# Attention probabilities: part of the chunk transposes moved from TensorE to DMA transposes on the sync queue

A Trainium2 kernel in raw Bass, reviewed for correctness before it was run.

## The reference

~~~python
import numpy as np
import jax
import jax.numpy as jnp
def _softmax(x, axis=-1):
    return jax.nn.softmax(x, axis=axis)
def _gelu(x):
    return jax.nn.gelu(x, approximate=True)
def _silu(x):
    return jax.nn.silu(x)
def _sigmoid(x):
    return jax.nn.sigmoid(x)
def _layernorm(x, axis=-1, eps=1e-05):
    m = jnp.mean(x, axis=axis, keepdims=True)
    v = jnp.var(x, axis=axis, keepdims=True)
    return (x - m) / jnp.sqrt(v + eps)
def _scatter_add(tgt, idx, src, axis=0):
    return tgt.at[idx].add(src)
def _segment_sum(src, seg, n):
    return jax.ops.segment_sum(src, seg, n)
kernel_name = 'mk_recurrent_d1_jaxref_r4_7fabcd'
def setup_inputs(seed: int=0):
    np.random.seed(seed)
    _w = jnp.asarray
    def _L0_attn_setup():
        import jax, jax.numpy as jnp
        import numpy as np
        B, S, D = (4, 512, 256)
        SCALE = 1.0 / np.sqrt(D)
        key = jax.random.key(seed)
        k1, k2, k3 = jax.random.split(key, 3)
        x = jax.random.normal(k1, (B, S, D), dtype=jnp.float32)
        bound = 1.0 / np.sqrt(D)
        W_qk = jax.random.uniform(k2, (D, D), minval=-bound, maxval=bound, dtype=jnp.float32)
        W_v = jax.random.uniform(k3, (D, D), minval=-bound, maxval=bound, dtype=jnp.float32)
        alibi_slope = jnp.full((1,), 0.5, dtype=jnp.float32)
        return {'x': x, 'W_qk': W_qk, 'W_v': W_v, 'alibi_slope': alibi_slope}
    _L0_attn_in = _L0_attn_setup()
    def _L0_ffn_setup():
        import math
        import jax, jax.numpy as jnp
        import numpy as np
        B, S, D, F, E = (8, 512, 256, 1024, 8)
        CAPACITY_FACTOR = 1.0
        key = jax.random.key(seed)
        k1, k2, k3, k4 = jax.random.split(key, 4)
        x = jax.random.normal(k1, (B, S, D), dtype=jnp.float32)
        Wr = jax.random.normal(k2, (D, E), dtype=jnp.float32) * (1.0 / math.sqrt(D))
        W1 = jax.random.normal(k3, (E, D, F), dtype=jnp.float32) * (1.0 / math.sqrt(D))
        W2 = jax.random.normal(k4, (E, F, D), dtype=jnp.float32) * (1.0 / math.sqrt(F))
        return {'x': x, 'Wr': Wr, 'W1': W1, 'W2': W2}
    _L0_ffn_in = _L0_ffn_setup()
    _d = {'L0_attn_x': _L0_attn_in['x'], 'L0_attn_W_qk': _L0_attn_in['W_qk'], 'L0_attn_W_v': _L0_attn_in['W_v'], 'L0_attn_alibi_slope': _L0_attn_in['alibi_slope'], 'L0_ffn_Wr': _L0_ffn_in['Wr'], 'L0_ffn_W1': _L0_ffn_in['W1'], 'L0_ffn_W2': _L0_ffn_in['W2']}
    _x0 = _d['L0_attn_x']
    _d['L0_attn_x'] = jax.random.normal(jax.random.fold_in(jax.random.key(seed), 1), (2, 2048, 256), dtype=_x0.dtype)
    del _x0
    return _d
def reference(L0_attn_x, L0_attn_W_qk, L0_attn_W_v, L0_attn_alibi_slope, L0_ffn_Wr, L0_ffn_W1, L0_ffn_W2):
    def _L0_attn_ref(x, W_qk, W_v, alibi_slope):
        import jax, jax.numpy as jnp
        import numpy as np
        B, S, D = (4, 512, 256)
        SCALE = 1.0 / np.sqrt(D)
        seq_len = x.shape[1]
        scores = jnp.einsum('bqe,bke->bqk', x @ W_qk, x) * SCALE
        kpos = jnp.arange(seq_len, dtype=x.dtype)[None, :]
        qpos = jnp.arange(seq_len, dtype=x.dtype)[:, None]
        scores = scores + (kpos - qpos) * alibi_slope[0]
        causal = qpos >= kpos
        scores = jnp.where(causal, scores, -jnp.inf)
        attn = jax.nn.softmax(scores, axis=-1)
        v = x @ W_v.T
        return jnp.einsum('bqk,bkd->bqd', attn, v)
    def _L0_ffn_ref(x, Wr, W1, W2):
        import math
        import jax, jax.numpy as jnp
        import numpy as np
        B, S, D, F, E = (8, 512, 256, 1024, 8)
        CAPACITY_FACTOR = 1.0
        b, s, d = x.shape
        t = b * s
        cap = max(math.ceil(t * CAPACITY_FACTOR / E), 1)
        xf = x.reshape(t, d)
        probs = jax.nn.softmax(xf.astype(jnp.float32) @ Wr, axis=-1)
        eidx = jnp.argmax(probs, axis=-1)
        p_tok = jnp.take_along_axis(probs, eidx[:, None], axis=1)[:, 0]
        onehot = jax.nn.one_hot(eidx, E, dtype=jnp.int32)
        rank_all = jnp.cumsum(onehot, axis=0) - onehot
        rank = jnp.take_along_axis(rank_all, eidx[:, None], axis=1)[:, 0]
        keep = rank < cap
        slot = jnp.where(keep, rank, cap)
        dispatch = jnp.zeros((E, cap + 1), dtype=jnp.int32).at[eidx, slot].set(jnp.arange(t, dtype=jnp.int32))
        valid = jnp.zeros((E, cap + 1), dtype=bool).at[eidx, slot].set(keep)
        dispatch = dispatch[:, :cap]
        valid = valid[:, :cap]
        xe = xf[dispatch]
        h = jnp.maximum(jnp.einsum('ecd,edf->ecf', xe, W1), 0.0)
        ye = jnp.einsum('ecf,efd->ecd', h, W2)
        pe = p_tok[dispatch]
        ye = ye * (pe * valid.astype(ye.dtype))[:, :, None]
        y = jnp.zeros((t, d), dtype=x.dtype).at[dispatch.reshape(-1)].add(ye.reshape(E * cap, d).astype(x.dtype))
        return y.reshape(b, s, d)
    x = L0_attn_x
    xn = _layernorm(x, axis=-1)
    s = _L0_attn_ref(xn, L0_attn_W_qk, L0_attn_W_v, L0_attn_alibi_slope)
    g = _silu(_L0_ffn_ref(xn, L0_ffn_Wr, L0_ffn_W1, L0_ffn_W2))
    x = x + s * g
    return x
_drawn_inputs = setup_inputs
def setup_inputs(seed=0):
    import zlib
    import numpy as np
    out = dict(_drawn_inputs(seed))
    spreads = {}
    factors = {'L0_attn_W_qk': 3.262}
    for name, (base, spread) in spreads.items():
        noise = np.random.default_rng([zlib.crc32(name.encode()), seed]).standard_normal(out[name].shape)
        drawn = base * np.exp(spread * noise) if base else spread * noise
        out[name] = jnp.asarray(drawn.astype(out[name].dtype))
    for name, factor in factors.items():
        out[name] = (out[name] * factor).astype(out[name].dtype)
    return out
~~~

## The kernel before

This version passed the check below.

Parts that the change does not touch are left out, as marked.

~~~python
from contextlib import ExitStack
import concourse.bass as bass
from concourse import mybir
P = 128
B, S, D = 2, 2048, 256
E, F = 8, 1024
T = B * S
CAP = T // E
KD = D // P
NT = S // P
TILES = B * NT
GT = 4
GTOK = GT * P
NG = NT // GT
GROUPS = B * NG
NF = F // P
SJ = CAP // P
ROW = D + 8
PCOL, TCOL = 0, 1
NOWHERE = float(1 << 20)
PIECE = 512
WCOLS = KD * F
PIECES = WCOLS // PIECE
X_UP = 2.0 ** 2
ACC_DOWN = 2.0 ** -8 / X_UP
W_TOP = 14
E_TOP = 4
UNDO = 2.0 ** 8
SM_SCALE = 2.0 ** -4
P_UP = 2.0 ** 14
VCOLS = D + 2
EPS = 1e-5
HALVED = 6
PICK, SPLIT, QRY, VAL = -2, -1, 0, KD
RANK = HALVED
UNITS = HALVED + 1
LATE = GROUPS - 1
REST = TILES - GT
HB = 4
NX = 3
LEAD = 2
SPLIT_AT = {1: (0, 1), 2: (2,), 3: (3,), 4: (4,), 5: (5,), 6: (6, 7)}
MAX_AT = {2: (0, 1), 3: (2, 3), 4: (4, 5), 5: (6, 7)}
# ... lines 44 to 47 left out
ALU = mybir.AluOpType
ACT = mybir.ActivationFunctionType
AX = mybir.AxisListType
def chunks(t):
    return t % NT // GT + 1 if 0 <= t < TILES else 0
def chunk_no(t, c):
    return sum(chunks(k) for k in range(t)) + c
def chunk_blocks(t, c):
    return GT if c < chunks(t) - 1 else t % GT + 1
def key_slot(b, g):
# ... lines 58 to 62 left out
def layer_kernel(nc, x, w_qk, w_v, slope, w_r, w_e, out, slots, rows, tops, gates):
    with ExitStack() as ctx:
        def sb(name, shape, dt=F32):
            return ctx.enter_context(nc.sbuf_tensor(name, shape, dt))
        def sem(name):
            return ctx.enter_context(nc.semaphore(name))
# ... lines 69 to 121 left out
        kmax = sb("kmax", [P, GT])
        chosen = sb("chosen", [P, GT, E], F16)
        counts = sb("counts", [P, GT + 1, E])
        place = sb("place", [P, GT, E])
# ... lines 126 to 129 left out
        room = sb("room", [P, GT])
        far = sb("far", [P, GT])
        limit = sb("limit", [P, GT])
        keep = sb("keep", [P, GT])
        kept = sb("kept", [P, GT])
        slot_idx = [sb(f"slot_idx{k}", [P, GT], U32) for k in range(NX)]
        taken = sb("taken", [P, E])
        token = sb("token", [P, GT])
        sc = sb("sc", [P, 2, S])
        cmin = sb("cmin", [P, 2, NG])
        rmin = sb("rmin", [P, 2])
        rinv = sb("rinv", [P, 2])
        pT_h = sb("pT_h", [P, 2, S], F16)
        pT_l = sb("pT_l", [P, 2, S], F16)
        wsmall = sc[:, 1, 0:3 * KD * D].rearrange("p (a k n) -> p a k n", a=3, k=KD)
        raw = sb("raw", [P, 2, WCOLS])
        wraw = [sc, raw]
        w_h = [sb(f"w_h{k}", [P, 2, WCOLS], F16) for k in range(2)]
        w_l = [sb(f"w_l{k}", [P, 2, WCOLS], F16) for k in range(2)]
        pmax = sb("pmax", [P, 2, PIECES])
        wmax = sb("wmax", [P, 2])
        wtop = sb("wtop", [P, 2])
        wrow = sb("wrow", [2, 1])
        wrep = sb("wrep", [2, P])
        wexp = sb("wexp", [P, 2])
        wup = [sb(f"wup{k}", [P, 2]) for k in range(2)]
        wdn = sb("wdn", [P, 2])
        ymul = [sb(f"ymul{k}", [P, 1]) for k in range(2)]
        xeT = [sb(f"xeT{k}", [P, 2 * KD, CAP], F16) for k in range(2)]
        enote = [sb(f"enote{k}", [P, SJ, ROW - D]) for k in range(2)]
        pk = [sb(f"pk{k}", [P, SJ]) for k in range(2)]
        get_idx = [sb(f"get_idx{k}", [P, SJ], U32) for k in range(2)]
        put_idx = [sb(f"put_idx{k}", [P, SJ], U32) for k in range(2)]
        hid_h = sb("hid_h", [P, HB, CAP], F16)
        hid_l = sb("hid_l", [P, HB, CAP], F16)
        gate = sb("gate", [P, SJ, D])
        wall = gate.rearrange("p j d -> p (j d)")[:, 0:2 * P]
        back = [[backs[:, j, :] for j in range(SJ)],
                [xg[j // 2].rearrange("p g d -> p (g d)")[:, j % 2 * 2 * D:(j % 2 + 1) * 2 * D] for j in range(SJ)]]
        warm = sb("warm", [P, 4])
        bank = [ctx.enter_context(nc.psum_tensor(f"bank{k}", [P, 512], F32)) for k in range(8)]
        sc_ps, tr_ps, pv_ps, aux = bank[0:2], bank[2:4], bank[4:6], bank[6:8]
        small_turn, small_back = bank[1][0:3, 0:P], bank[6][:, 0:3]
        x_ps = [pv_ps[h][:, :].bitcast(F16) for h in range(2)]
        w_turn, w_back = aux[0][0:2, 0:P], aux[1][:, 0:2]
        y_ps = [[bank[2 + 2 * k + j // 2][:, j % 2 * D:(j % 2 + 1) * D] for j in range(SJ)] for k in range(2)]
        x_in = [sem(f"x_in{k}") for k in range(2)]
        small_in = sem("small_in")
        slope_in = sem("slope_in")
        slots_empty = sem("slots_empty")
        out_first = [sem(f"out_first{k}") for k in range(2)]
        rows_x = [sem(f"rows_x{k}") for k in range(2)]
# ... lines 182 to 222 left out
        below_made = sem("below_made")
        lexp_made = sem("lexp_made")
        chosen_made = sem("chosen_made")
        prob_set = sem("prob_set")
        slot_made = sem("slot_made")
        score_full = sem("score_full")
        score_read = sem("score_read")
        least_made = sem("least_made")
        exp_made = sem("exp_made")
        turned = sem("turned")
        pT_hi = sem("pT_hi")
        pT_lo = sem("pT_lo")
        pv_full = sem("pv_full")
        s_made = sem("s_made")
        w_maxed = sem("w_maxed")
        w_put = sem("w_put")
        w_spread = sem("w_spread")
        w_turned = sem("w_turned")
        w_repeated = sem("w_repeated")
        w_told = sem("w_told")
        w_scaled = sem("w_scaled")
        w_hi = sem("w_hi")
        w_lo = sem("w_lo")
        idx_made = sem("idx_made")
        h_full = sem("h_full")
# ... lines 248 to 262 left out
        gates_e = gates.rearrange("(e j p) d -> e p j d", p=P, j=SJ)
        last_s, last_g, last_in = so[LATE % 2], so[1 - LATE % 2], xn
        slots_e = slots.rearrange("(e j p) d -> e p j d", p=P, j=SJ)
        slots_r = slots[:, 0:D].bitcast(F16).rearrange("(e r) d -> e r d", r=CAP)
        w_k = w_e.rearrange("e k p n -> e p k n")
        block = ctx.enter_context(nc.Block())
        def score_bank(t, n):
            return aux[n % 2] if t == REST else sc_ps[n % 2]
        def least(t):
            return cmin[:, t % 2, 0:1] if chunks(t) == 1 else rmin[:, t % 2:t % 2 + 1]
        def steps(t):
            return range(max(coming(t), chunks(t), left(t)))
        def last_step(t, c):
            return c == len(steps(t)) - 1
        def units_after(t, c):
            g, j = t // GT + 1, t % GT
            first, last = c == 0, last_step(t, c)
            early = {0: [(1, QRY), (1, QRY + 1)], 1: [(1, VAL), (1, VAL + 1), (0, PICK)],
                     2: [(1, VAL + 2), (1, VAL + 3)], 3: [(0, RANK)] * first, 4: [(1, PICK)] * last,
                     5: [(1, RANK)] * last, 6: [(2, QRY), (2, QRY + 1)] * first + [(2, VAL), (2, VAL + 1)] * last,
                     7: [(2, VAL + 2), (2, VAL + 3)] * last, 8: [(2, PICK)] * first + [(2, RANK)] * (c == 1),
                     NT + GT: [(NG + 1, RANK)] * first}.get(t, [])
            if g >= LATE or t < 2 * GT:
                mine = []
            elif j == 0:
                mine = [QRY, QRY + 1] * last
            elif j < GT - 1:
                mine = [VAL + 2 * j - 2, VAL + 2 * j - 1] * last
            else:
                mine = [PICK] * first + [RANK] * (last and g != NG + 1)
            later = [(n, SPLIT) for n in SPLIT_TILE if (t, c) == (SPLIT_TILE[n], 1 if chunks(t) == GT else len(steps(t)) - 1)]
            end = {REST - 8: [SPLIT] * first,
                   REST - 5: [VAL, VAL + 1] * last,
                   REST - 4: [VAL + 2, VAL + 3] * first + [PICK] * (c == 1),
                   REST - 3: [RANK] * first,
                   REST - 2: [QRY, QRY + 1] * last}.get(t, [])
            return early + [(g, n) for n in mine] + later + [(LATE, n) for n in end]
        SPLIT_TILE = {2: 3, 3: 6, 4: 10, 5: 13, 6: 15}
        STATS_TILE = {4: 3, 8: 4, 11: 5, 13: 6, 14: 7}
        FIRST_MAX, FIRST_SCALE, FIRST_SPLIT = (9, 9, 9, 9, 10, 10, 10, 11), 12, (13, 13, 13, 14, 15, 20, 21, 22)
        SECOND_MAX = (25, 25, 26, 26, 26, 27, 27, 27)
        SECOND_LOAD = 23
        FIRST_ROWS = REST - 2
# ... lines 306 to 334 left out
        def _(sp):
# ... lines 336 to 339 left out
            def spread(e):
# ... lines 341 to 343 left out
                sp.dma_start(wall[:, :], tops[e, 0:2 * P].partition_broadcast(P)).then_inc(w_spread, 16)
            def turn(g):
                at = key_slot(g // NG, g % NG)
                if g > NG:
                    sp.wait_ge(score_full, chunk_no(NT, 0))
                for j in range(GT):
                    sp.wait_ge(xn_lo, parts_to(g, j))
                    sp.dma_start_transpose(xT[:, at, j, :, :], halves[g % NX][:, j, :]).then_inc(xT_in[g % NX], 16)
            def group_out(g):
                k, n = g % 2, (g // 2 + 1) * 16
# ... lines 354 to 362 left out
                sp.wait_ge(rows_x[k], n)
                sp.dma_start(xg[k][:, :, :], x_g[g + 2]).then_inc(x_in[k], 16)
            def group_s(g):
                sp.wait_ge(s_made, g * GT + GT)
                sp.dma_start(rows_g[g][:, :, D:2 * D], so[g % 2][:, :, :]).then_inc(rows_s[g % 2], 16)
            def next_rows(e):
                k = e % 2
                if e >= 2:
                    sp.wait_ge(h_full, (e - 1) * NF)
                    sp.wait_ge(idx_made, e - 1)
                sp.dma_start(enote[k][:, :, :], slots_e[e][:, :, D:ROW]).then_inc(enote_in[k], 16)
                sp.dma_start_transpose(xeT[k][:, :, :], slots_r[e]).then_inc(xeT_in[k], 16)
            def next_weights(e):
                k = e % 2
                sp.wait_ge(w_lo, (e - 1) * 2 * PIECES)
                sp.dma_start(wraw[k][:, :, :], w_k[e]).then_inc(w_in[k], 16)
            sp.wait_ge(small_in, 48)
            group_out(0)
            group_in(0)
            sp.dma_start(raw[:, :, :], w_k[0]).then_inc(w_in[1], 16)
            for t in range(REST):
                g = t // GT
                if t % GT == 0 and g + 1 < LATE and g + 1 != NG + 1:
                    group_out(g + 1)
                if t % GT == 1:
                    if g + 1 <= NG:
                        group_in(g + 1)
                    if g:
                        group_s(g - 1)
                if t == SPLIT_TILE[NG + 1]:
                    group_out(NG + 1)
                    group_in(NG + 1)
                for n in (*SPLIT_TILE, LATE):
                    if t == SPLIT_TILE.get(n, REST - 8):
                        turn(n)
                if t == FIRST_SCALE - 1:
                    spread(0)
                if t == SECOND_LOAD:
                    sp.wait_ge(w_lo, 2 * PIECES)
                    sp.dma_start(raw[:, :, :], w_k[1]).then_inc(w_in[1], 16)
                if t == FIRST_ROWS:
                    for k in range(NX):
                        sp.wait_ge(slots_out[k], len(range(k, GROUPS, NX)) * GT * 16)
                    next_rows(0)
                    next_rows(1)
            spread(1)
            sp.wait_ge(turned, chunk_no(REST, 0))
            sp.dma_start(sc[:, :, :], w_k[2]).then_inc(w_in[0], 16)
            group_s(LATE - 1)
            def gates_out(e):
                sp.wait_ge(gate_made, (e + 1) * SJ + 2 * SJ)
                sp.dma_start(gates_e[e], gate[:, :, :]).then_inc(gates_put, 16)
            for e in range(E):
                if e + 3 < E:
                    next_weights(e + 3)
                if e + 2 < E:
                    next_rows(e + 2)
                if e == E - 2:
                    sp.wait_ge(xn_lo, parts_to(LATE, GT - 1))
                    sp.dma_start(last_in[:, :, :], x_g[LATE]).then_inc(last_x, 16)
                gates_out(e)
            for j in range(GT):
                if j < 2:
                    sp.wait_ge(mixed_pool, j + 1)
                else:
                    sp.wait_ge(mixed_dve, j - 1)
                sp.dma_start(out_g[LATE][:, j, :], last_s[:, j, :]).then_inc(out_last, 16)
            sp.wait_ge(out_last, GT * 16)
        @block.gpsimd
        def _(pool):
            g_ = nc.gpsimd
            count = [0]
            def step(ins):
                count[0] += 1
# ... lines 437 to 458 left out
            for k in range(NX):
                g_.memset(note[k], 0.0).then_inc(consts_made, 1)
            g_.memset(v_h[:, :, :, D:D + 1], 1.0).then_inc(consts_made, 1)
            g_.iota(bias[:, :], pattern=[[1, S]], base=P - S, channel_multiplier=-1,
                    allow_small_or_imprecise_dtypes=True).then_inc(bias_raw, 1)
            def inverse(g):
# ... lines 465 to 476 left out
                g_.tensor_tensor(rstd[k][:, :], newton[:, :], rec[:, :], ALU.mult).then_inc(rstd_made, 1)
            def slope_bias(cols):
                return g_.tensor_scalar(bias[:, cols], bias[:, cols], bias_mul[:, 0:1], 1.0, ALU.mult, ALU.mult)
            def normed(g):
# ... lines 481 to 515 left out
            g_.tensor_scalar(xn[:, GT - 1, :], xg[1][:, GT - 1, :], mv[1][:, GT - 1, 0:1], rstd[1][:, GT - 1:GT],
                             ALU.subtract, ALU.mult).then_inc(xn_rest, 1)
            pool.wait_ge(xn_lo, parts_to(1, GT - 1))
            slope_bias(slice(0, S - GTOK)).then_inc(bias_rest, 1)
            pool.sem_inc(gate_made, 2 * SJ)
            pool.sem_inc(done_made, SJ)
            pool.sem_inc(put_over, 1)
            for g in range(GROUPS):
# ... lines 524 to 538 left out
                for j in range(GT):
                    g_.indirect_dma_start(
                        slots[:, :], bass.IndirectOffsetOnAxis(ap=slot_idx[k][:, j:j + 1], axis=0),
                        xnr[k][:, j, :], None, bounds_check=T - 1, oob_is_err=False).then_inc(slots_out[k], 16)
            def fetch(e, k, j):
                g_.indirect_dma_start(
                    back[k][j][:, :], None, rows[:, :],
                    bass.IndirectOffsetOnAxis(ap=get_idx[k][:, j:j + 1], axis=0)).then_inc(back_in[j], 16)
            for k in range(2):
                n = len(range(k, LATE, 2)) * 16
# ... lines 549 to 587 left out
            for j in range(GT):
                g_.indirect_dma_start(
                    last_g[:, j, :], None, gates[:, :],
                    bass.IndirectOffsetOnAxis(ap=slot_idx[LATE % NX][:, j:j + 1], axis=0),
                    bounds_check=T - 1, oob_is_err=False).then_inc(last_gates, 16)
            pool.wait_ge(last_gates, GT * 16)
            pool.wait_ge(last_x, 16)
# ... lines 595 to 602 left out
        def _(dve):
# ... lines 604 to 635 left out
            def split(g):
# ... lines 637 to 643 left out
                for j in parts(g):
# ... lines 645 to 648 left out
                    v.scalar_tensor_tensor(xn_l[k][:, j, :], xn[:, j, :], X_UP, xn_h[k][:, j, :],
                                           ALU.mult, ALU.subtract).then_inc(xn_lo, 1)
            def rear(g):
                dve.wait_ge(x_turned, 2 * g + 2)
# ... lines 653 to 680 left out
            def query_weights():
                dve.wait_ge(small_hi, 1)
                v.scalar_tensor_tensor(wqk_l[:, :, :], wsmall[:, 0], small_up[:, 0:1], wqk_h[:, :, :],
                                       ALU.mult, ALU.subtract).then_inc(ready, 1)
            def value_weights():
                dve.wait_ge(small_hi, 2)
# ... lines 687 to 693 left out
            def unit(g, n):
# ... lines 695 to 706 left out
                if n < VAL:
                    v.scalar_tensor_tensor(qT_l[g % 2][:, n - QRY, :], a[:, :], ACC_DOWN, qT_h[g % 2][:, n - QRY, :],
                                           ALU.mult, ALU.subtract).then_inc(aux_read, 1)
                    if (g, n) == (1, VAL - 1):
                        norm_var(2)
                elif n < RANK:
                    j = n - VAL
                    v.scalar_tensor_tensor(v_l[:, at, j, :], a[:, 0:D], ACC_DOWN, v_h[:, at, j, 0:D],
                                           ALU.mult, ALU.subtract).then_inc(aux_read, 1)
                else:
                    dve.wait_ge(aux_full, u + 1)
                    v.tensor_copy(counts[:, :, :], a[:, 0:(GT + 1) * E].rearrange("p (j e) -> p j e", e=E)
                                  ).then_inc(aux_read, 1)
            def choose(g):
# ... lines 721 to 724 left out
                v.tensor_tensor(below[:, :, :], logits[:, g % 2], lmax[:, :].unsqueeze(2).to_broadcast([P, GT, E]),
                                ALU.subtract).then_inc(below_made, 1)
                dve.wait_ge(below_made, g + 1)
                step(v.scalar_tensor_tensor(key[:, :, :], below[:, :, :], 0.0, ranks[:, :, :],
# ... lines 729 to 736 left out
            def score(t, c):
                n, w, k = chunk_no(t, c), chunk_blocks(t, c) * P, t % 2
                lo = S - P - t % NT * P + c * GTOK
                dve.wait_ge(score_full, n + 1)
                if (t, c) == (GT, 0):
                    dve.wait_ge(bias_rest, 1)
                last = v.tensor_tensor_reduce(sc[:, k, c * GTOK:c * GTOK + w], score_bank(t, n)[:, 0:w],
                                              bias[:, lo:lo + w], score_mul[:, 0:1], 3e38, ALU.add, ALU.min,
                                              cmin[:, k, c:c + 1])
                last.then_inc(score_read, 1)
                if c == chunks(t) - 1:
                    dve.wait_ge(score_read, n + 1)
                    if c:
                        v.tensor_reduce(rmin[:, k:k + 1], cmin[:, k, 0:c + 1], AX.X, ALU.min
                                        ).then_inc(least_made, 1)
                    else:
                        dve.sem_inc(least_made, 1)
            def low(t, c):
                n, w = chunk_no(t, c), chunk_blocks(t, c) * P
                cols = slice(c * GTOK, c * GTOK + w)
                dve.wait_ge(pT_hi, n + 1)
                v.scalar_tensor_tensor(pT_l[:, t % 2, cols], tr_ps[n % 2][:, 0:w], P_UP, pT_h[:, t % 2, cols],
                                       ALU.mult, ALU.subtract).then_inc(pT_lo, 1)
            def finish(t):
                k, g = t % 2, t // GT
                dve.wait_ge(pv_full, t + 1)
                step(v.reciprocal(rinv[:, k:k + 1], pv_ps[k][:, D:D + 1]))
                if t >= REST + 2:
                    j = t - REST
                    v.scalar_tensor_tensor(last_s[:, j, :], pv_ps[k][:, 0:D], rinv[:, k:k + 1], last_g[:, j, :],
                                           ALU.mult, ALU.mult).then_inc(s_made, 1)
                    dve.wait_ge(s_made, t + 1)
                    dve.wait_ge(last_x, 16)
                    v.tensor_tensor(last_s[:, j, :], last_s[:, j, :], last_in[:, j, :], ALU.add).then_inc(mixed_dve, 1)
                    return
                if t % GT == 0 and g >= 2:
                    dve.wait_ge(rows_s[g % 2], g // 2 * 16)
                v.tensor_scalar(so[g % 2][:, t % GT, :], pv_ps[k][:, 0:D], rinv[:, k:k + 1], value_mul[:, 0:1],
                                ALU.mult, ALU.mult).then_inc(s_made, 1)
            def largest(buf, q):
                m, cols = piece(q)
                last = v.tensor_reduce(pmax[:, m, q % PIECES:q % PIECES + 1], buf[:, m, cols], AX.X, ALU.max,
                                       apply_absolute_value=True)
                if q == 2 * PIECES - 1:
                    step(last)
                    v.tensor_reduce(wmax[:, :], pmax[:, :, :], AX.X, ALU.max).then_inc(w_maxed, 1)
            def repeat_top(e):
                dve.wait_ge(w_turned, e - 1)
                step(v.tensor_reduce(wrow[:, :], w_turn, AX.X, ALU.max))
                v.tensor_copy(wrep[:, :], wrow[:, 0:1].to_broadcast([2, P])).then_inc(w_repeated, 1)
            def scale(e, k):
                if e < 2:
                    dve.wait_ge(w_spread, e * 16 + 16)
# ... lines 790 to 796 left out
            def split_low(buf, e, k, q):
                m, cols = piece(q)
                dve.wait_ge(w_hi, e * 2 * PIECES + q + 1)
                v.scalar_tensor_tensor(w_l[k][:, m, cols], buf[:, m, cols], wup[k][:, m:m + 1], w_h[k][:, m, cols],
                                       ALU.mult, ALU.subtract).then_inc(w_lo, 1)
            def take_rows(e):
                k = e % 2
# ... lines 804 to 810 left out
            def hidden(m, f):
                dve.wait_ge(h_hi, m + 1)
                v.scalar_tensor_tensor(hid_l[:, f % HB, :], sc_ps[f % 2][:, :], 0.0, hid_h[:, f % HB, :],
                                       ALU.max, ALU.subtract).then_inc(h_lo, 1)
            split(0)
            query_weights()
# ... lines 817 to 872 left out
            def expert(e):
                k, o, more, far = e % 2, 1 - e % 2, e + 1 < E, e + 2 < E
                for f in range(NF):
# ... lines 876 to 889 left out
                    if far:
                        if f == min(MAX_AT):
                            dve.wait_ge(w_in[k], e // 2 * 16 + (48 if k else 16))
                        for q in MAX_AT.get(f, ()):
                            largest(wraw[k], q)
# ... lines 895 to 903 left out
        def _(act):
            a_ = nc.scalar
            act.dma_start(wsmall[:, 1], w_v.rearrange("(k p) n -> p k n", p=P)).then_inc(small_in, 16)
            act.dma_start(xg[0][:, :, :], x_g[0]).then_inc(x_in[0], 16)
            act.wait_ge(small_in, 48)
            act.dma_start(xg[1][:, :, :], x_g[1]).then_inc(x_in[1], 16)
            act.wait_ge(consts_made, 1)
            act.dma_start(slots.rearrange("(k p) r -> p k r", p=P),
                          empty[:, :].unsqueeze(1).to_broadcast([P, T // P, ROW])).then_inc(slots_empty, 16)
            def split(g):
                k = g % NX
                if g >= NX:
                    act.wait_ge(slots_out[k], g // NX * GT * 16)
                    if g - NX < 2:
                        act.wait_ge(x_turned, (g - NX) * 2 + 2)
                    else:
                        act.wait_ge(xT_in[k], turned_to(g - NX))
                for j in parts(g):
                    act.wait_ge(xn_made, parts_to(g, j.start))
                    if g == 1 and j.stop == GT:
                        act.wait_ge(xn_rest, 1)
                    a_.activation(xn_h[k][:, j, :], xn[:, j, :], ACT.Copy, scale=X_UP).then_inc(xn_hi, 1)
            def chance(g):
                act.wait_ge(below_made, g + 1)
                a_.activation(lexp[:, :, :], below[:, :, :], ACT.Exp).then_inc(lexp_made, 1)
            def unit(g, n):
                if n == RANK:
# ... lines 931 to 934 left out
                u = unit_no(g, n)
                a, at = aux[u % 2], key_slot(g // NG, g % NG)
                act.wait_ge(aux_full, u + 1)
                if n < VAL:
                    a_.activation(qT_h[g % 2][:, n - QRY, :], a[:, :], ACT.Copy, scale=ACC_DOWN).then_inc(hi_made, 1)
                else:
                    if g >= 2 and n == VAL:
                        act.wait_ge(below_made, g - 1)
                    a_.activation(logits[:, g % 2, n - VAL, :], a[:, D:D + E], ACT.Copy, scale=logit_mul[:, 0:1]
                                  ).then_inc(logits_made, 1)
                    a_.activation(v_h[:, at, n - VAL, 0:D], a[:, 0:D], ACT.Copy, scale=ACC_DOWN).then_inc(hi_made, 1)
            def probs(t, cs):
                k = t % 2
                act.wait_ge(least_made, t + 1)
                for c in cs:
                    cols = slice(c * GTOK, c * GTOK + chunk_blocks(t, c) * P)
                    a_.activation(sc[:, k, cols], sc[:, k, cols], ACT.Exp, bias=least(t), scale=-1.0
                                  ).then_inc(exp_made, 1)
            def high(t, c):
                n, w = chunk_no(t, c), chunk_blocks(t, c) * P
                act.wait_ge(turned, n + 1)
                a_.activation(pT_h[:, t % 2, c * GTOK:c * GTOK + w], tr_ps[n % 2][:, 0:w], ACT.Copy, scale=P_UP
                              ).then_inc(pT_hi, 1)
            def split_high(buf, e, k, q):
                m, cols = piece(q)
                act.wait_ge(w_scaled, e + 1)
                a_.activation(w_h[k][:, m, cols], buf[:, m, cols], ACT.Copy, scale=wup[k][:, m:m + 1]
                              ).then_inc(w_hi, 1)
            def hidden(m, f):
                act.wait_ge(h_full, m + 1)
                a_.activation(hid_h[:, f % HB, :], sc_ps[f % 2][:, :], ACT.Relu).then_inc(h_hi, 1)
            def small_highs():
                front(0)
                a_.activation(wvr_h[:, :, D:D + E], wsmall[:, 2, :, 0:E], ACT.Copy, scale=small_up[:, 2:3]
                              ).then_inc(small_hi, 1)
                for k in range(KD):
                    act.wait_ge(wv_turned, k + 1)
                    a_.activation(wvr_h[:, k, 0:D], tr_ps[k][:, 0:D], ACT.Copy, scale=small_up[:, 1:2]
                                  ).then_inc(small_hi, 1)
            def front(g):
                act.wait_ge(x_turned, 2 * g + 1)
                a_.activation(xT[:, g, 0:2, :, :].rearrange("p j k t -> p (j k t)"), x_ps[0][:, :], ACT.Copy
                              ).then_inc(xT_front, 1)
            act.wait_ge(small_scaled, 1)
            a_.activation(wqk_h[:, :, :], wsmall[:, 0], ACT.Copy, scale=small_up[:, 0:1]).then_inc(small_hi, 1)
            split(0)
            act.wait_ge(bias_raw, 1)
            a_.activation(bias[:, S - GTOK:S], bias[:, S - GTOK:S], ACT.Copy, scale=bias_mul[:, 0:1]
                          ).then_inc(bias_made, 1)
# ... lines 984 to 1012 left out
            for t in range(REST):
                tile(t)
            act.wait_ge(consts_made, 1)
            a_.activation(warm[:, 0:1], empty[:, 0:1], ACT.Silu)
            for f in range(LEAD):
                hidden(f, f)
            def expert(e):
                k, o, more = e % 2, 1 - e % 2, e + 1 < E
                for f in range(NF):
# ... lines 1022 to 1029 left out
                    if more:
                        for q in SPLIT_AT.get(f, ()):
                            split_high(wraw[o], e + 1, o, q)
                act.wait_ge(idx_made, e + 1)
                if e:
                    act.wait_ge(gates_put, e * 16)
                for j in range(SJ):
                    act.wait_ge(y_full, e * (SJ // 2) + j // 2 + 1)
                    act.wait_ge(done_made, e * SJ + SJ)
                    a_.activation(gate[:, j, :], y_ps[k][j], ACT.Silu, scale=pk[k][:, j:j + 1]).then_inc(gate_made, 1)
            for e in range(E):
                expert(e)
# ... lines 1042 to 1044 left out
        def _(pe):
            def product(ps, a_h, a_l, b_h, b_l, first, last, shared=False):
                pe.matmul(ps, a_h, b_h, start=first, stop=False, skip_group_check=shared)
                pe.matmul(ps, a_h, b_l, start=False, stop=False, skip_group_check=shared)
# ... lines 1049 to 1088 left out
            def score(t, c):
                n, m, w, g = chunk_no(t, c), chunk_blocks(t, c), chunk_blocks(t, c) * P, t // GT
                at = key_slot(t // NT, c)
                if c == 0 and t % GT == 0:
                    pe.wait_ge(aux_read, unit_no(g, VAL - 1) + 1)
                if n >= 2:
                    pe.wait_ge(score_read, n - 1)
                rows_ = slice(t % GT * P, (t % GT + 1) * P)
                for d in range(KD):
                    last = product(score_bank(t, n)[:, 0:w], qT_h[g % 2][:, d, rows_], qT_l[g % 2][:, d, rows_],
                                   xT[:, at, 0:m, d, :], xT[:, at, 0:m, KD + d, :], d == 0, d == KD - 1)
                last.then_inc(score_full, 1)
            def turn(t, c):
                n = chunk_no(t, c)
                pe.wait_ge(exp_made, n + 1)
                if n >= 2:
                    pe.wait_ge(pT_lo, n - 1)
                for q in range(chunk_blocks(t, c)):
                    col = c * GTOK + q * P
                    last = pe.transpose(tr_ps[n % 2][:, q * P:(q + 1) * P], sc[:, t % 2, col:col + P], ident[:, :])
                last.then_inc(turned, 1)
            def values(t, c):
                n, at = chunk_no(t, c), key_slot(t // NT, c)
                pe.wait_ge(pT_lo, n + 1)
                if c == chunks(t) - 1:
                    pe.wait_ge(aux_read, unit_no(t // GT, VAL + t % GT) + 1)
                if c == 0 and t >= 2:
                    pe.wait_ge(s_made, t - 1)
                for q in range(chunk_blocks(t, c)):
                    kb = c * GT + q
                    rows_ = slice(kb * P, (kb + 1) * P)
                    pe.matmul(pv_ps[t % 2][:, 0:D + 1], pT_h[:, t % 2, rows_], v_h[:, at, q, 0:D + 1],
                              start=kb == 0, stop=False)
                    pe.matmul(pv_ps[t % 2][:, 0:D], pT_h[:, t % 2, rows_], v_l[:, at, q, :], start=False, stop=False)
                    last = pe.matmul(pv_ps[t % 2][:, 0:D + 1], pT_l[:, t % 2, rows_], v_h[:, at, q, 0:D + 1],
                                     start=False, stop=kb == t % NT)
                if c == chunks(t) - 1:
                    last.then_inc(pv_full, 1)
            def up(e, f, k, first=False):
                if f == 0:
                    pe.wait_ge(w_lo, e * 2 * PIECES + PIECES)
                    pe.wait_ge(xeT_in[k], e // 2 * 16 + 16)
                if not first:
                    pe.wait_ge(h_lo, e * NF + f - 1)
                for d in range(KD):
                    cols = slice(d * F + f * P, d * F + (f + 1) * P)
                    last = product(sc_ps[f % 2][:, :], w_h[k][:, 0, cols], w_l[k][:, 0, cols],
                                   xeT[k][:, d, :], xeT[k][:, KD + d, :], d == 0, d == KD - 1)
                last.then_inc(h_full, 1)
            def down(e, f, k, tiles=range(SJ)):
# ... lines 1139 to 1141 left out
                pe.wait_ge(h_lo, e * NF + f + 1)
                cols = slice(f * D, (f + 1) * D)
                for j in tiles:
                    rows_ = slice(j * P, (j + 1) * P)
                    last = product(y_ps[k][j], hid_h[:, f % HB, rows_], hid_l[:, f % HB, rows_],
                                   w_h[k][:, 1, cols], w_l[k][:, 1, cols], f == 0 and j % 2 == 0, f == NF - 1, True)
# ... lines 1148 to 1153 left out
            def turn_x(g, h):
                if g:
                    pe.wait_ge(xT_rear if h else xT_front, 1)
                for j in range(2 * h, 2 * h + 2):
                    pe.wait_ge(xn_lo, parts_to(g, j))
# ... lines 1159 to 1182 left out
            score(0, 0)
            unit(0, VAL + 1)
            turn_x(1, 0)
            turn_x(1, 1)
            unit(0, VAL + 2)
            unit(0, VAL + 3)
            def tile(t):
                for c in steps(t):
                    if c < coming(t):
                        score(t + 1, c)
                    if c < left(t):
                        values(t - 1, c)
                    if c < chunks(t):
                        turn(t, c)
                    for g, n in units_after(t, c):
                        unit(g, n)
            for t in range(REST):
                tile(t)
            pe.wait_ge(score_read, chunk_no(REST, 0))
            up(0, 0, 0, True)
            for c in range(chunks(REST - 1)):
                values(REST - 1, c)
            up(0, 1, 0, True)
            pe.wait_ge(s_made, REST)
            def expert(e):
                k, o, more = e % 2, 1 - e % 2, e + 1 < E
                for f in range(NF):
                    if f + LEAD < NF:
                        up(e, f + LEAD, k)
                    elif more:
                        up(e + 1, f + LEAD - NF, o)
                    if not more and f < 2:
                        if f == 0:
                            pe.wait_ge(w_scaled, E)
# ... lines 1217 to 1242 left out
def kernel(**inputs):
# ... lines 1244 to 1256 left out
    args = [nc.dram_tensor(n, a.shape, mybir.dt.from_np(a.dtype), kind="ExternalInput").ap()
            for n, a in arrays.items()]
    args.append(nc.dram_tensor("out_0", (T, D), F32, kind="ExternalOutput").ap())
    args.append(nc.dram_tensor("slots", (T, ROW), F32).ap())
    args.append(nc.dram_tensor("rows", (REST * P, 2 * D), F32).ap())
    args.append(nc.dram_tensor("tops", (E + 1, 3 * P), F32).ap())
    args.append(nc.dram_tensor("gates", (T, D), F32).ap())
# ... lines 1264 to 1267 left out
~~~

## The change

The change takes some of the probability transposes off TensorE and out of the two `tr_ps` banks. For tiles with three or four key chunks, the middle chunks are split into high and low fp16 halves in row form in `p_rows`. One DMA transpose on the sync engine then places both halves in `pT`. The two halves now sit side by side per key block in one `pT` tensor, so both transpose paths feed the same matmuls. New counters `turn_no` and `dma_no` number the two kinds of chunk, and the sync engine issues its chunk and group transposes in step order.

~~~diff
--- before.py
+++ after.py
@@ -138,10 +138,9 @@
         sc = sb("sc", [P, 2, S])
         cmin = sb("cmin", [P, 2, NG])
         rmin = sb("rmin", [P, 2])
         rinv = sb("rinv", [P, 2])
-        pT_h = sb("pT_h", [P, 2, S], F16)
-        pT_l = sb("pT_l", [P, 2, S], F16)
+        pT = sb("pT", [P, 2, NT, 2, P], F16)
         wsmall = sc[:, 1, 0:3 * KD * D].rearrange("p (a k n) -> p a k n", a=3, k=KD)
         raw = sb("raw", [P, 2, WCOLS])
         wraw = [sc, raw]
         w_h = [sb(f"w_h{k}", [P, 2, WCOLS], F16) for k in range(2)]
@@ -165,8 +164,9 @@
         gate = sb("gate", [P, SJ, D])
         wall = gate.rearrange("p j d -> p (j d)")[:, 0:2 * P]
         back = [[backs[:, j, :] for j in range(SJ)],
                 [xg[j // 2].rearrange("p g d -> p (g d)")[:, j % 2 * 2 * D:(j % 2 + 1) * 2 * D] for j in range(SJ)]]
+        p_rows = [sb(f"p_rows{k}", [P, GT, 2, P], F16) for k in range(2)]
         warm = sb("warm", [P, 4])
         bank = [ctx.enter_context(nc.psum_tensor(f"bank{k}", [P, 512], F32)) for k in range(8)]
         sc_ps, tr_ps, pv_ps, aux = bank[0:2], bank[2:4], bank[4:6], bank[6:8]
         small_turn, small_back = bank[1][0:3, 0:P], bank[6][:, 0:3]
@@ -231,8 +231,9 @@
         exp_made = sem("exp_made")
         turned = sem("turned")
         pT_hi = sem("pT_hi")
         pT_lo = sem("pT_lo")
+        pT_in = [sem(f"pT_in{k}") for k in range(2)]
         pv_full = sem("pv_full")
         s_made = sem("s_made")
         w_maxed = sem("w_maxed")
         w_put = sem("w_put")
@@ -273,8 +274,26 @@
         def steps(t):
             return range(max(coming(t), chunks(t), left(t)))
         def last_step(t, c):
             return c == len(steps(t)) - 1
+        def by_dma(t, c):
+            if t == REST - 1:
+                return False
+            return c in {3: (1,), 4: (1, 2)}.get(chunks(t), ())
+        def turn_no(t, c):
+            return sum(not by_dma(k, m) for k in range(t) for m in range(chunks(k))) + sum(not by_dma(t, m) for m in range(c))
+        def dma_no(t, c):
+            return chunk_no(t, c) - turn_no(t, c)
+        def chunk_cols(t, c):
+            return slice(c * GTOK, c * GTOK + chunk_blocks(t, c) * P)
+        def turned_halves(t, c):
+            at = pT[:, t % 2, c * GT:c * GT + chunk_blocks(t, c), :, :]
+            return at[:, :, 0, :], at[:, :, 1, :]
+        def row_halves(t, c):
+            k = dma_no(t, c) % 2
+            return p_rows[k][:, :, 0, :], p_rows[k][:, :, 1, :]
+        def in_blocks(ap):
+            return ap.rearrange("p (b t) -> p b t", t=P)
         def units_after(t, c):
             g, j = t // GT + 1, t % GT
             first, last = c == 0, last_step(t, c)
             early = {0: [(1, QRY), (1, QRY + 1)], 1: [(1, VAL), (1, VAL + 1), (0, PICK)],
@@ -371,8 +390,15 @@
                     sp.wait_ge(h_full, (e - 1) * NF)
                     sp.wait_ge(idx_made, e - 1)
                 sp.dma_start(enote[k][:, :, :], slots_e[e][:, :, D:ROW]).then_inc(enote_in[k], 16)
                 sp.dma_start_transpose(xeT[k][:, :, :], slots_r[e]).then_inc(xeT_in[k], 16)
+            def chunk_turn(t, c):
+                i = dma_no(t, c)
+                sp.wait_ge(pT_lo, chunk_no(t, c) + 1)
+                sp.wait_ge(pv_full, t - 1)
+                sp.dma_start_transpose(pT[:, t % 2, c * GT:c * GT + GT, :, :].rearrange("p b h t -> p (b h) t"),
+                                       p_rows[i % 2][:, :, :, :].rearrange("p b h t -> p (b h t)")
+                                       ).then_inc(pT_in[i % 2], 16)
             def next_weights(e):
                 k = e % 2
                 sp.wait_ge(w_lo, (e - 1) * 2 * PIECES)
                 sp.dma_start(wraw[k][:, :, :], w_k[e]).then_inc(w_in[k], 16)
@@ -391,11 +417,14 @@
                         group_s(g - 1)
                 if t == SPLIT_TILE[NG + 1]:
                     group_out(NG + 1)
                     group_in(NG + 1)
-                for n in (*SPLIT_TILE, LATE):
-                    if t == SPLIT_TILE.get(n, REST - 8):
-                        turn(n)
+                for c in steps(t):
+                    if by_dma(t, c):
+                        chunk_turn(t, c)
+                    for n, m in units_after(t, c):
+                        if m == SPLIT:
+                            turn(n)
                 if t == FIRST_SCALE - 1:
                     spread(0)
                 if t == SECOND_LOAD:
                     sp.wait_ge(w_lo, 2 * PIECES)
@@ -405,9 +434,10 @@
                         sp.wait_ge(slots_out[k], len(range(k, GROUPS, NX)) * GT * 16)
                     next_rows(0)
                     next_rows(1)
             spread(1)
-            sp.wait_ge(turned, chunk_no(REST, 0))
+            sp.wait_ge(turned, turn_no(REST, 0))
+            sp.wait_ge(pT_lo, chunk_no(REST, 0))
             sp.dma_start(sc[:, :, :], w_k[2]).then_inc(w_in[0], 16)
             group_s(LATE - 1)
             def gates_out(e):
                 sp.wait_ge(gate_made, (e + 1) * SJ + 2 * SJ)
@@ -420,8 +450,12 @@
                 if e == E - 2:
                     sp.wait_ge(xn_lo, parts_to(LATE, GT - 1))
                     sp.dma_start(last_in[:, :, :], x_g[LATE]).then_inc(last_x, 16)
                 gates_out(e)
+            for t in range(REST, TILES):
+                for c in steps(t):
+                    if by_dma(t, c):
+                        chunk_turn(t, c)
             for j in range(GT):
                 if j < 2:
                     sp.wait_ge(mixed_pool, j + 1)
                 else:
@@ -752,12 +786,16 @@
                     else:
                         dve.sem_inc(least_made, 1)
             def low(t, c):
                 n, w = chunk_no(t, c), chunk_blocks(t, c) * P
-                cols = slice(c * GTOK, c * GTOK + w)
                 dve.wait_ge(pT_hi, n + 1)
-                v.scalar_tensor_tensor(pT_l[:, t % 2, cols], tr_ps[n % 2][:, 0:w], P_UP, pT_h[:, t % 2, cols],
-                                       ALU.mult, ALU.subtract).then_inc(pT_lo, 1)
+                if by_dma(t, c):
+                    hi, lo = row_halves(t, c)
+                    p = sc[:, t % 2, chunk_cols(t, c)]
+                else:
+                    hi, lo = turned_halves(t, c)
+                    p = tr_ps[n % 2][:, 0:w]
+                v.scalar_tensor_tensor(lo, in_blocks(p), P_UP, hi, ALU.mult, ALU.subtract).then_inc(pT_lo, 1)
             def finish(t):
                 k, g = t % 2, t // GT
                 dve.wait_ge(pv_full, t + 1)
                 step(v.reciprocal(rinv[:, k:k + 1], pv_ps[k][:, D:D + 1]))
@@ -951,11 +989,20 @@
                     a_.activation(sc[:, k, cols], sc[:, k, cols], ACT.Exp, bias=least(t), scale=-1.0
                                   ).then_inc(exp_made, 1)
             def high(t, c):
                 n, w = chunk_no(t, c), chunk_blocks(t, c) * P
-                act.wait_ge(turned, n + 1)
-                a_.activation(pT_h[:, t % 2, c * GTOK:c * GTOK + w], tr_ps[n % 2][:, 0:w], ACT.Copy, scale=P_UP
-                              ).then_inc(pT_hi, 1)
+                if by_dma(t, c):
+                    i = dma_no(t, c)
+                    act.wait_ge(exp_made, n + 1)
+                    if i >= 2:
+                        act.wait_ge(pT_in[i % 2], i // 2 * 16)
+                    hi, _ = row_halves(t, c)
+                    p = sc[:, t % 2, chunk_cols(t, c)]
+                else:
+                    act.wait_ge(turned, turn_no(t, c) + 1)
+                    hi, _ = turned_halves(t, c)
+                    p = tr_ps[n % 2][:, 0:w]
+                a_.activation(hi, in_blocks(p), ACT.Copy, scale=P_UP).then_inc(pT_hi, 1)
             def split_high(buf, e, k, q):
                 m, cols = piece(q)
                 act.wait_ge(w_scaled, e + 1)
                 a_.activation(w_h[k][:, m, cols], buf[:, m, cols], ACT.Copy, scale=wup[k][:, m:m + 1]
@@ -1108,20 +1155,24 @@
                     last = pe.transpose(tr_ps[n % 2][:, q * P:(q + 1) * P], sc[:, t % 2, col:col + P], ident[:, :])
                 last.then_inc(turned, 1)
             def values(t, c):
                 n, at = chunk_no(t, c), key_slot(t // NT, c)
-                pe.wait_ge(pT_lo, n + 1)
+                if by_dma(t, c):
+                    i = dma_no(t, c)
+                    pe.wait_ge(pT_in[i % 2], i // 2 * 16 + 16)
+                else:
+                    pe.wait_ge(pT_lo, n + 1)
                 if c == chunks(t) - 1:
                     pe.wait_ge(aux_read, unit_no(t // GT, VAL + t % GT) + 1)
                 if c == 0 and t >= 2:
                     pe.wait_ge(s_made, t - 1)
                 for q in range(chunk_blocks(t, c)):
                     kb = c * GT + q
-                    rows_ = slice(kb * P, (kb + 1) * P)
-                    pe.matmul(pv_ps[t % 2][:, 0:D + 1], pT_h[:, t % 2, rows_], v_h[:, at, q, 0:D + 1],
+                    p_h, p_l = pT[:, t % 2, kb, 0, :], pT[:, t % 2, kb, 1, :]
+                    pe.matmul(pv_ps[t % 2][:, 0:D + 1], p_h, v_h[:, at, q, 0:D + 1],
                               start=kb == 0, stop=False)
-                    pe.matmul(pv_ps[t % 2][:, 0:D], pT_h[:, t % 2, rows_], v_l[:, at, q, :], start=False, stop=False)
-                    last = pe.matmul(pv_ps[t % 2][:, 0:D + 1], pT_l[:, t % 2, rows_], v_h[:, at, q, 0:D + 1],
+                    pe.matmul(pv_ps[t % 2][:, 0:D], p_h, v_l[:, at, q, :], start=False, stop=False)
+                    last = pe.matmul(pv_ps[t % 2][:, 0:D + 1], p_l, v_h[:, at, q, 0:D + 1],
                                      start=False, stop=kb == t % NT)
                 if c == chunks(t) - 1:
                     last.then_inc(pv_full, 1)
             def up(e, f, k, first=False):
@@ -1191,9 +1242,9 @@
                     if c < coming(t):
                         score(t + 1, c)
                     if c < left(t):
                         values(t - 1, c)
-                    if c < chunks(t):
+                    if c < chunks(t) and not by_dma(t, c):
                         turn(t, c)
                     for g, n in units_after(t, c):
                         unit(g, n)
             for t in range(REST):
~~~

## The check

The check is the build for the chip, then a run in the instruction-level simulator with its race detector on. The run must end, and the outputs must be finite and agree with the reference within bounds. The ways it can end:

A. it passes
B. a data race: two accesses to the same memory (SBUF, PSUM or DRAM) that nothing orders, a PSUM bank conflict among them
C. a semaphore race: a wait that different increments can meet, or an increment or clear that is not ordered with a wait and can change what the wait sees
D. deadlock or hang: instructions wait on each other for ever, whether the build finds the cycle, the simulator stops, or the run times out
E. NaN or inf turns up in an output or on the way
F. wrong values: finite, but they differ from the reference by more than the check allows
G. a read of memory that was never written or still holds another tile's data, or an access out of bounds
H. the build refuses the kernel: no space, an operand or instruction that the hardware rules do not allow, or a check of the builder such as low-precision accumulation
I. the chip stops the program with an error

## The review, before the run

**Numbering.** `by_dma` picks c=1 for tiles 8–11 and 24–26, and c=1,2 for tiles 12–15 and 28–31. Tile 27 is excluded. These are never last chunks, so each has four full blocks. `turned` rises only for TensorE chunks, and `high` waits `turn_no(t, c) + 1`. This is consistent.

**`p_rows`.** ACT writes the high half after `pT_in[i % 2] >= i // 2 * 16`, so DMA i-2 has landed. DVE follows on `pT_hi`, and SP follows on `pT_lo`. Two DMAs on one `pT_in` semaphore are never in flight together. Safe.

**`pT`.** SP waits `pv_full >= t - 1`, so tile t-2 has been consumed before its slot is overwritten. TensorE chunks are still ordered by `turned`, which follows the earlier `values` in PE order. Safe.

**`sc`.** ACT and DVE now read it directly. `high` waits `exp_made`, and `low` waits `pT_hi`. The score of tile t+2 comes later in DVE order, and `turn(t+1, 0)` on PE has also waited on `pT_lo`. The `w_k[2]` load gained a `pT_lo` wait. Safe.

**`tr_ps` banks.** `turn` still waits `pT_lo >= n - 1`, and `pT_lo` counts both kinds of chunk. A skipped bank is only freed earlier. Safe.

**Layout.** The DMA reads [128, 1024] ordered (b h t) and writes [128, 8, 128]. Block b, half h lands at `pT[:, t % 2, kb, h, :]`, which `values` reads. It has the same form as the existing `xT` transpose. All transposes are on the SP stream. Numerics are unchanged.

**Space.** `pT` has the size of the two tensors it replaces. `p_rows` adds 4 KiB per partition. The hidden allocations leave a small build risk.

**Order on SP: the least trusted place.** SP now carries transposes that PE waits for, and it also carries older blocking waits. The group transposes moved into the step loop at the `SPLIT` position. `SPLIT_TILE[5]` is 13 and `chunks(13)` is 4, so `(5, SPLIT)` falls at step (13, 1). SP's order in tile 13 is:

1. `chunk_turn(13, 1)`
2. `turn(5)`
3. `chunk_turn(13, 2)`

`turn(5)` has g > NG (5 > 4), so it first runs `sp.wait_ge(score_full, chunk_no(NT, 0))`. That count is 4·(1+2+3+4) = 40, meaning every score of tiles 0–15. The fortieth is `score(15, 3)`.

PE issues it in tile 14, at step 3. In each step PE runs `score(t + 1, c)` and then `values(t - 1, c)`. The order in tile 14 is `score(15, 2)`, `values(13, 2)`, then `score(15, 3)`.

`values(13, 2)` belongs to a DMA chunk. Its `dma_no` is 4 (tiles 8–11) + 2 (tile 12) + 1 = 7, so PE waits `pT_in[1] >= 64`. Only `chunk_turn(13, 2)` supplies the last 16.

The cycle closes:
- SP sits in `turn(5)` with `score_full` at 39, needing 40.
- PE sits in `values(13, 2)`, needing the DMA that SP would issue next.
- `score(15, 3)` is behind PE's wait, and nothing else increments `score_full`.

In the old code the same SP wait was harmless, because `values(13, 2)` depended only on `pT_lo`. The wait guards batch-0 keys in `xT`, so dropping it would not be a repair. `chunk_turn(13, 2)` must be issued before `turn(5)` blocks, which means moving that group transpose later on SP.

**Other SP waits.** `turn(6)` at (15, 1) needs the same 40 scores, but they belong to tile 14, so it would be fine alone. The tail transposes come after `gates_out(E - 1)`; that looks compatible with ACT finishing the last expert first, though the PE lines there are not shown.

No race or bad value was found before tile 13, so the hang should come first.

A 4%, B 3%, C 1%, D 87%, E 0.5%, F 1%, G 0.5%, H 2.5%, I 0.5%

Forecast: D

## The result

The version deadlocked.

~~~text
DeadlockException: Deadlock detected!
simulate(): machine quiescent with 62 timeline(s) still parked — deadlock:
  core 0 I-156: parked on SemWait { wait: SyncWait { sync_type: semaphore, id: 169, ant_name: Some("score_full"), wait_mode: sem_ge_imm, wait_value: Some(40), wait_reg: None }, receive_overhead_ns: 0 }
  core 0 I-1873: parked on SemWait { wait: SyncWait { sync_type: semaphore, id: 174, ant_name: Some("pT_hi"), wait_mode: sem_ge_imm, wait_value: Some(35), wait_reg: None }, receive_overhead_ns: 7 }
  core 0 I-1875: parked on DeviceAcquire { device: Engine { engine: DVE, component: WAIT_STAGE }, role: OTHER, parts: DeviceParts { mask: 65535, mode: 0 } }
  core 0 I-1877: parked on DeviceAcquire { device: Engine { engine: DVE, component: WAIT_STAGE }, role: OTHER, parts: DeviceParts { mask: 65535, mode: 0 } }
  core 0 I-1879: parked on DeviceAcquire { device: Engine { engine: DVE, component: WAIT_STAGE }, role: OTHER, parts: DeviceParts { mask: 65535, mode: 0 } }
  core 0 I-1881: parked on DeviceAcquire { device: Engine { engine: DVE, component: WAIT_STAGE }, role: OTHER, parts: DeviceParts { mask: 65535, mode: 0 } }
  core 0 I-1883: parked on DeviceAcquire { device: Engine { engine: DVE, component: WAIT_STAGE }, role: OTHER, parts: DeviceParts { mask: 65535, mode: 0 } }
  core 0 I-1885: parked on DeviceAcquire { device: Engine { engine: DVE, component: WAIT_STAGE }, role: OTHER, parts: DeviceParts { mask: 65535, mode: 0 } }
  core 0 I-1887: parked on DeviceAcquire { device: Engine { engine: DVE, component: WAIT_STAGE }, role: OTHER, parts: DeviceParts { mask: 65535, mode: 0 } }
  core 0 I-1888: parked on DeviceAcquire { device: Engine { engine: DVE, component: WAIT_STAGE }, role: OTHER, parts: DeviceParts { mask: 65535, mode: 0 } }
  core 0 I-3049: parked on SemWait { wait: SyncWait { sync_type: semaphore, id: 177, ant_name: Some("pT_in1"), wait_mode: sem_ge_imm, wait_value: Some(64), wait_reg: None }, receive_overhead_ns: 8 }
  core 0 I-3051: parked on DeviceAcquire { device: Engine { engine: Activation, component: WAIT_STAGE }, role: OTHER, parts: DeviceParts { mask: 65535, mode: 0 } }
  core 0 I-3053: parked on DeviceAcquire { device: Engine { engine: Activation, component: WAIT_STAGE }, role: OTHER, parts: DeviceParts { mask: 65535, mode: 0 } }
  core 0 I-3054: parked on DeviceAcquire { device: Engine { engine: Activation, component: WAIT_STAGE }, role: OTHER, parts: DeviceParts { mask: 65535, mode: 0 } }
[cut]
~~~

## The repair

A later version passed the same check. Against the failing version:

~~~diff
--- before.py
+++ after.py
@@ -415,21 +415,21 @@
                         group_in(g + 1)
                     if g:
                         group_s(g - 1)
                 if t == SPLIT_TILE[NG + 1]:
                     group_out(NG + 1)
                     group_in(NG + 1)
                 for c in steps(t):
                     if by_dma(t, c):
                         chunk_turn(t, c)
-                    for n, m in units_after(t, c):
-                        if m == SPLIT:
-                            turn(n)
+                for n in (*SPLIT_TILE, LATE):
+                    if t == {5: 14, LATE: REST - 8}.get(n, SPLIT_TILE.get(n)):
+                        turn(n)
                 if t == FIRST_SCALE - 1:
                     spread(0)
                 if t == SECOND_LOAD:
                     sp.wait_ge(w_lo, 2 * PIECES)
                     sp.dma_start(raw[:, :, :], w_k[1]).then_inc(w_in[1], 16)
                 if t == FIRST_ROWS:
                     for k in range(NX):
                         sp.wait_ge(slots_out[k], len(range(k, GROUPS, NX)) * GT * 16)
                     next_rows(0)
~~~

## Why

**Which instruction is parked.** The tool shows `score_full` parked at `wait_value: Some(40)`. On SP that wait is in `turn(g)`: `if g > NG: sp.wait_ge(score_full, chunk_no(NT, 0))`. With NG = 4, tiles 0–15 hold 4·(1+2+3+4) = 40 chunks. `turn(5)` is the first call to reach this wait. Later calls ask for the same 40, so the parked call is `turn(5)`.

**Code order on SP.** The change issues group transposes inside the step loop, wherever `units_after` yields `SPLIT`. `SPLIT_TILE` gives tile 13 for group 5. Since `chunks(13)` is 4, the unit falls at step 1. SP's order is therefore `chunk_turn(13, 1)`, `turn(5)`, `chunk_turn(13, 2)`.

**Code order on PE.** The fortieth score is `score(15, 3)`, at step 3 of tile 14. One step earlier PE runs `values(13, 2)`. DMA chunks number 0–3 for tiles 8–11, 4–5 for tile 12 and 6–7 for tile 13. So `values(13, 2)` has i = 7 and waits `pT_in[1]` ≥ 64. Chunks 1, 3 and 5 supply 48, and only `chunk_turn(13, 2)` adds the last 16.

**The cycle.** SP waits in `turn(5)` for `score(15, 3)`. PE holds that score behind `values(13, 2)`. That step needs the DMA which SP holds behind `turn(5)`.

**The other printed waits.** DVE's `pT_hi` ≥ 35 means n = 34. Tile 14 starts at chunk 32, so this is `low(14, 2)`. Its producer `high(14, 2)` has i = 9 and waits `pT_in[1]` ≥ 9 // 2 · 16 = 64. The printed `pT_in1` line fits that wait and stands beside entries queued on Activation, so it is most likely ACT's. ACT and DVE thus starve on the same missing 16. If DVE takes the chunks in order, being at n = 34 means that `high(14, 0)` is done, so PE has issued `turn(14, 0)`. PE is then already in tile 14.

**The repair.** It takes group transposes out of the step loop, after all `chunk_turn` calls of the tile, and moves group 5 to tile 14 through `{5: 14, LATE: REST - 8}`. SP now issues both chunk DMAs of tile 13, and those of tile 14, before `turn(5)` can block. `values(13, 2)` then gets its 64, PE reaches `score(15, 3)`, and the count becomes 40. This cures the cycle: the `score_full` wait, which keeps batch-0 keys in place, is untouched.

The entry for `LATE` keeps its old tile, and groups 2, 3 and 4 keep theirs. The move of group 6 to after `chunk_turn(15, 2)` has no part in this cycle, since the 40 scores precede tile 15.

**Not settled.**
- PE's own parked entry is not in the printed part of the output; by the code PE can get no further than `values(13, 2)`.
- The bodies of `coming` and `left` and the ACT and DVE tile loops are among the left-out lines. The PE order assumes that `coming` counts the next tile's chunks and `left` the previous tile's.
- By the count above, leaving `turn(5)` in tile 13 but after its chunk loop would also break this cycle (not run). Nothing shown says whether the further move to tile 14 is needed or only spares the chunk DMAs of tile 14 a delay.

## On a chip

It would hang on a chip too (not run there). The Trainium skill's architecture overview says that engines run their own instruction streams and meet only through semaphores, and its page on debugging hangs lists unsatisfiable semaphore waits as a cause of hangs. By the code's order, neither `score_full` nor `pT_in[1]` can ever reach its value.

## The review in hindsight

The review was right, and the deciding step was writing out SP's order in tile 13 and asking what feeds the wait inside `turn(5)`. From there it counted 40 scores, placed `score(15, 3)` after `values(13, 2)` on PE, and numbered the DMA to get `pT_in[1] >= 64`. The tool's values 40 and 64 match, and the repair moves the group transpose later on SP as the review asked.

There is one omission, which does not bear on the verdict. Under `p_rows` the review was right that ACT's wait `pT_in[i % 2] >= i // 2 * 16` protects the rows, but it did not follow that wait into the stall. `high(14, 2)` has i = 9 and needs the same 64, so ACT and then DVE stop as well. That is most likely the `pT_in1` line in the output.

The statement that `score_full` stands at 39 is also firmer than the evidence. The output gives the value awaited, not the value reached. The verdict needs only that it cannot reach 40.

## What to carry to other kernels

When an in-order queue takes on work that another engine waits for, list every blocking wait already on that queue and ask whether its producer now sits behind a wait for the new work. A wait that was harmless while its producer did not depend on later work of the queue can close a cycle. Place both sides in code order and count the semaphore to the trip where it blocks: here one transpose issued one step too early was enough. Where the order can be changed, repair by reordering the issue and check the new order the same way; keep the wait if it protects data.
